# A change to a kernel

A Trainium2 kernel in raw Bass. Each change is traced through the code before it is run; then its result is given, and at the end why.

## The inputs

The reference program's inputs, by name, type and shape:

~~~text
x: float32 [8, 512, 512]
condB_theta: float32 [8]
condB_phi: float32 [8]
condB_t: float32 [8]
condB_safetyscore: float32 [8]
condB_gatescore: float32 [8]
L1_cond_W1: float32 [128, 512]
L1_cond_b1: float32 [512]
L1_cond_W2: float32 [512, 512]
L1_cond_b2: float32 [512]
L1_cond_Wsc: float32 [512, 512]
L1_cond_bsc: float32 [512]
L1_cond_Wsh: float32 [512, 512]
L1_cond_bsh: float32 [512]
L1_cond_gamma: float32 [512, 512]
L1_cond_beta: float32 [512, 512]
L1_cond_W_in: float32 [512, 512]
L1_cond_b_in: float32 [512]
L1_cond_W_out: float32 [512, 512]
L1_cond_b_out: float32 [512]
L2_cond_U: float32 [512, 32]
L2_cond_V: float32 [512, 32]
L2_cond_safety_bias: float32 [512]
L2_cond_gate_w1: float32 [128, 512]
L2_cond_gate_b1: float32 [128]
L2_cond_gate_w2: float32 [1, 128]
L2_cond_gate_b2: float32 [1]
L2_cond_resp_w: float32 [512, 32]
L2_cond_resp_b: float32 [512]
L3_cond_Wq: float32 [512, 512]
L3_cond_bq: float32 [512]
L3_cond_Wk: float32 [512, 512]
L3_cond_bk: float32 [512]
L3_cond_Wv: float32 [512, 512]
L3_cond_bv: float32 [512]
L3_cond_Wo: float32 [512, 512]
L3_cond_bo: float32 [512]
L3_cond_W1: float32 [512, 2048]
L3_cond_b1: float32 [2048]
L3_cond_W2: float32 [2048, 512]
L3_cond_b2: float32 [512]
L3_cond_gamma1: float32 [512]
L3_cond_beta1: float32 [512]
L3_cond_gamma2: float32 [512]
L3_cond_beta2: float32 [512]
~~~

## The kernel

This version passes the check below. Parts that the changes do not touch are left out, as marked.

~~~python
import itertools
import collections
import math
from contextlib import ExitStack
import numpy as np
import concourse.bass as bass
import concourse.mybir as mybir
from concourse.alu_op_type import AluOpType as ALU
F32 = mybir.dt.float32
F32R = mybir.dt.float32r
ACT = mybir.ActivationFunctionType
P = 128
B, S, D = 8, 512, 512
J = D // P
T = S // P
H, DH = 16, 32
HG = P // DH
G = H // HG
# ... lines 19 to 21 left out
LN_EPS = 1e-5
# ... lines 23 to 41 left out
N_SMALLS = _n
CT, ST_, NST, CP, SP_, NSP, SCALE, SHIFT = 0, 1, 2, 3, 4, 5, 6, 6 + J
# ... lines 44 to 46 left out
def small(smalls, name, col=None):
    at, width = SMALL_AT[name]
    return smalls[:, at:at + width] if col is None else smalls[:, at + col:at + col + 1]
def aligned(address):
    return -(-address // 32) * 32
# ... lines 52 to 60 left out
def steps(*functions):
    return collections.namedtuple("Steps", [f.__name__ for f in functions])(*functions)
SEQ = [(0, 0)] + [block for b in range(B) for block in ([(0, b + 1)] if b + 1 < B else []) + [(1, b)]]
# ... lines 64 to 68 left out
BANK_OF = [u % 6 if u < SIX else 1 + u % 5 for u in range(J * len(SEQ))]
# ... lines 70 to 74 left out
def modulation_engines(nc, ctx, io, keep, psum):
    smalls, ident, pa = keep["smalls"], keep["ident"], keep["pa"]
    sb = keep["beside"]
    def sem(name):
        return nc.alloc_semaphore("a_" + name)
# ... lines 80 to 98 left out
    nmean, var, inv = sb("nmean", [P, 2 * B]), sb("var", [P, 2 * B]), sb("inv", [P, 2 * B])
# ... lines 100 to 116 left out
    lo_set, var_set = sem("lo_set"), sem("var_set")
    product, biased, result = sem("product"), sem("biased"), sem("result")
    gs_full, gs_set, gs_row, gs_root, gs_norms, gs_square, gs_scaled, gs_cut_a, gs_cut, gs_cut_out = (
        sem("gs_" + n) for n in ("full", "set", "row", "root", "norms", "square", "scaled", "cut_a", "cut", "cut_out"))
    bank = lambda u: psum[:, BANK_OF[u], :]
    stat_bank, gs_bank = psum[:, 6, :], psum[:, 7, :]
    t_bank = lambda k: psum[:, 2 + k, :]
    def freed(eng, u):
        st, b = SEQ[u // J]
# ... lines 126 to 201 left out
        def gs_columns(count=1):
# ... lines 203 to 205 left out
    def vector(dve):
# ... lines 207 to 221 left out
        def gs_step(count=1):
# ... lines 223 to 239 left out
        def mean(n):
# ... lines 241 to 243 left out
        def centre(n, *halves):
            st, b = SEQ[n]
            src = z[n % ZSLOTS] if st else x[b % XSLOTS]
            dve.wait_ge(nmean_set, n + 1)
            if st:
                dve.wait_ge(squared, n + 1)
            else:
                dve.wait_ge(rotated, 2 * b + 2)
            for half in halves or (0, 1):
                at = slice(2 * half, 2 * half + 2)
                if n == 0:
                    dve.wait_ge(gamma_ld[half], 16)
                dve.scalar_tensor_tensor(flat(z[n % ZSLOTS][:, at, :]), flat(src[:, at, :]), nmean[:, n:n + 1],
                                         flat(keep["gamma_t"][:, at, :]), ALU.add, ALU.mult).then_inc(centred, 1)
# ... lines 258 to 323 left out
    def scalar(act):
# ... lines 325 to 333 left out
        def squares(n):
            st, b = SEQ[n]
            act.wait_ge(nmean_set, n + 1)
            if st == 0:
                act.wait_ge(rotated, 2 * b + 2)
            else:
                act.wait_ge(biased, J * (b + 1))
            act.activation(junk, flat(z[n % ZSLOTS] if st else x[b % XSLOTS]), ACT.Square, bias=nmean[:, n:n + 1],
                           accum_out=ssq[:, n:n + 1]).then_inc(squared, 1)
        def silu_high(n, j):
# ... lines 344 to 347 left out
            act.activation(zs, zs, ACT.Silu, bias=pa[:, b, SHIFT + j:SHIFT + j + 1],
                           scale=pa[:, b, SCALE + j:SCALE + j + 1]).then_inc(silu, 1)
# ... lines 350 to 353 left out
        def bias(b, jo):
# ... lines 355 to 380 left out
    def tensor(pe):
        def mean(n):
            st, b = SEQ[n]
# ... lines 384 to 406 left out
        def half_product(n, jo, half):
            st, u = SEQ[n][0], J * n + jo
# ... lines 409 to 461 left out
    return {"sync": sync, "gpsimd": gpsimd, "vector": vector, "scalar": scalar, "tensor": tensor, "result": result,
            "stored": stored, "freed": freed, "multiplied": multiplied, "all_shifted": all_shifted, "layered": layered, "ident_made": ident_made, "small_ld": small_ld, "var_full": var_full, "gs_set": gs_set,
            "gs_norms": gs_norms, "gs_cut_out": gs_cut_out, "norms": norms}
# ... lines 465 to 470 stand in the diff
WIDTH = P * T * (T + 1) // 2
# ... lines 472 to 484 stand in the diff
    ("tin", 0, 3), ("tb", 0, 0), ("tb", 0, 1), ("tb", 0, 2), ("tb", 0, 3), ("q", 0, 0), ("k", 0, 0), ("v", 0, 0),
    ("pt", 1, 0), ("v", 0, 1), ("p", 1, 0), ("q", 0, 1), ("k", 0, 1), ("st", 1, 0), ("st", 1, 1), ("st", 1, 2),
    ("st", 1, 3), ("q", 0, 2), ("k", 0, 2), ("tin", 1, 0), ("tin", 1, 1), ("tin", 1, 2), ("tin", 1, 3), ("v", 0, 3),
    ("v", 0, 2), ("q", 0, 3), ("k", 0, 3), ("tb", 1, 0), ("tb", 1, 1), ("tb", 1, 2), ("tb", 1, 3), ("q", 1, 0), ("k", 1, 0),
    ("pt", 2, 0), ("p", 2, 0),
# ... lines 490 to 506 left out
def attention_engines(nc, ctx, io, keep, psum, modulation):
    smalls, ident, pb, pooled = keep["smalls"], keep["ident"], keep["pb"], keep["pooled"]
    def sb(name, shape, dt=F32):
        return ctx.enter_context(nc.sbuf_tensor("b_" + name, shape, dt))
    def sem(name):
        return ctx.enter_context(nc.semaphore("b_" + name))
# ... lines 513 to 519 left out
    qk, tok, x = keep["samples"][:, 0, :, :], keep["samples"][:, 1, :, :], keep["tokens"]
    first, first_d = keep["raw"][:, 4, :, :], keep["raw"][:, 5, :, :]
    d_out, v_other = keep["result"][:, 0::2, :], keep["result"][:, 1::2, :]
    xh, xl = keep["normed"][:, 0:J, :], keep["normed"][:, J:2 * J, :]
# ... lines 524 to 535 left out
    mask = sb("mask", [P, S])
    mx = [sb(f"mx{k}", [P, HG, T]) for k in range(2)]
    max_hi, max_lo = (keep["maxima"][DH * k:DH * k + 2 * T, :] for k in range(2))
    sums, logs = [sb(f"sums{k}", [P, HG, T]) for k in range(2)], sb("logs", [P, HG, T])
# ... lines 540 to 545 stand in the diff
    by_tile = lambda a: a.rearrange("p (t k) -> p t k", t=T)
    tokens_of = lambda b: x if b == AFTER else tok
# ... lines 548 to 557 left out
    bias = tuple(small(smalls, n) for n in ("bq", "bk", "bv"))
# ... lines 559 to 563 left out
    row_made, mask_made = sem("row_made"), sem("mask_made")
    x_ld, x2_st, d_st, sample_ld = sem("x_ld"), sem("x2_st"), keep["d_st"], keep["sample_ld"]
    stack_ld = [sem(f"stack_ld{h}") for h in range(HG)]
    pj_full, pj_act, pj_dve = sem("pj_full"), sem("pj_act"), sem("pj_dve")
# ... lines 568 to 570 left out
    v_done, log_set, shift_set = sem("v_done"), sem("log_set"), sem("shift_set")
# ... lines 572 to 577 stand in the diff
    ctx_bank = psum[:, 1, :]
    max_out = ctx_bank[0:2 * T, 0:P]
    def wait_full(eng, name):
        eng.wait_ge(pj_full, PJ[name] + 1)
    def wait_taken(eng, name):
        who, count = PJ_TAKEN[PJ[name]]
        eng.wait_ge({"act": pj_act, "dve": pj_dve}[who], count)
    def wait_context(eng, n, j):
        eng.wait_ge(v_done, T * n + CTX_ORDER.index(j) + 1)
# ... lines 587 to 592 stand in the diff
        def constants():
# ... lines 594 to 603 left out
        def stack_rows(n, heads):
# ... lines 605 to 607 left out
            for h in heads:
                for row, (a, step) in enumerate(((1, 1), (0, 2), (1, 2))):
                    sp.dma_start(stack[n % 2][row * DH:(row + 1) * DH, 2 * h:2 * h + 2, :].bitcast(F32),
                                 qk[h * DH:(h + 1) * DH, a:a + step + 1:step, :]).then_inc(stack_ld[h], 16)
# ... lines 612 to 617 left out
        def steered_out(b):
            wait_taken(sp, ("st", b, J - 1))
# ... lines 620 to 626 stand in the diff
                sp.wait_ge(modulation["stored"][0], 16 * 2)
            sp.dma_start(x[:], sample_at(io["x1"], b)).then_inc(x_ld, 16)
        def attention_out(b, j):
            wait_taken(sp, ("wo", b, j))
            sp.dma_start(sample_at(io["d"], b)[:, j, :], d_out[:, j % 2, :]).then_inc(d_st[j % 2], 16)
        def first_after():
            wait_full(sp, ("v", B - 1, V_TILES[1][-1]))
# ... lines 634 to 637 left out
        def slots():
            for n in STEADY:
# ... lines 640 to 644 left out
                max_rows(n - 1, 1)
# ... lines 646 to 666 stand in the diff
                wait_full(pool, ("k", b - 1, G - 1))
                wait_full(pool, ("v", b - 1, V_TILES[1][-1]))
            pool.tensor_copy(by_tile(xh[:, j, :]), scaled(b, j)).then_inc(xh_set, 1)
            pool.wait_ge(xh_set, J * b + j + 1)
            pool.tensor_tensor(by_tile(xl[:, j, :]), scaled(b, j), by_tile(xh[:, j, :].bitcast(F32)), ALU.subtract).then_inc(xl_set, 1)
        def stacked_ones():
            wait_full(pool, ("q", 0, 0))
            for k in range(2):
                pool.memset(stack[k][3 * DH:3 * DH + 2, 1::2, :].bitcast(F32), 1.0).then_inc(mask_made, 1)
        def cut_later(n, half):
# ... lines 677 to 681 left out
        def mask_and_low():
# ... lines 683 to 691 left out
        def slots():
            for n in STEADY:
                b, g = divmod(n, G)
# ... lines 695 to 705 stand in the diff
            dve.memset(psb[3 * R:3 * R + 2, :].bitcast(F32), 1.0).then_inc(row_made, 1)
            dve.tensor_scalar(half_b2[:], small(smalls, "gate_b2"), 0.5, None, ALU.mult)
            dve.tensor_scalar(gate_w2[:], ident[:], 0.0, small(smalls, "gate_w2"), ALU.mult, ALU.add).then_inc(gate_dve, 1)
# ... lines 709 to 774 left out
        def max_unit(n, u):
            h, tiles = u // len(U_TILES), U_TILES[u % len(U_TILES)]
            if (n, u) == (0, 0):
                dve.wait_ge(mask_made, 2)
            if n >= 2 and u == 0:
                dve.wait_ge(e_act, exps_until(n - 2, UNITS - 1))
            dve.wait_ge(s_full, UNITS * n + u + 1)
            at = 0
            for t in tiles:
                width = P * (t + 1)
                got = sc(n, u)[:, at:at + width]
                last = dve.tensor_tensor_reduce(got, got, mask[:, S - width:S], -INV_SQRT_DH, -2.0 * MASKED, ALU.add, ALU.min,
                                                mx[n % 2][:, h, t:t + 1])
                at += width
            last.then_inc(s_dve, 1)
# ... lines 790 to 805 left out
        def values_out(b, t):
            wait_full(dve, ("v", b, t))
            if b == 1 and t in V_TILES[0]:
                dve.wait_ge(modulation["stored"][3], 16 * 2)
            if b and t in V_TILES[1]:
                wait_context(dve, G * b - 1, t)
            if b > 1 and t in V_TILES[0]:
                wait_context(dve, G * (b - 1) - 1, t)
            dve.tensor_copy(v_at(b, t), pj(("v", b, t))).then_inc(pj_dve, 1)
# ... lines 815 to 820 left out
            dve.tensor_scalar(d_out[:, j % 2, :], pj(("wo", b, j)), small(smalls, "bo", j), None, ALU.add).then_inc(pj_dve, 1)
# ... lines 822 to 826 left out
        def p_low(b):
# ... lines 828 to 830 left out
            dve.tensor_tensor(psb[R:2 * R, :], pj(("p", b, 0))[R:2 * R, :], psb[R:2 * R, :].bitcast(F32),
                              ALU.subtract).then_inc(pj_dve, 1)
        def steered(b, j):
            wait_full(dve, ("st", b, j))
            dve.scalar_tensor_tensor(x[:, j, :], pj(("st", b, j)), pb[:, b, STRENGTH:STRENGTH + 1], x[:, j, :], ALU.mult,
                                     ALU.add).then_inc(pj_dve, 1)
# ... lines 837 to 849 stand in the diff
        def shift_rows(n, half):
            dve.wait_ge(log_set, 2 * n + half + 1)
            both = two_heads(mx[n % 2], half)
            dve.tensor_tensor(both, both, two_heads(logs, half), ALU.subtract).then_inc(shift_set, 1)
        def ctx_low(n):
            dve.wait_ge(ch_set, n + 1)
            dve.scalar_tensor_tensor(low_at(n), ctx_bank, bias[2][:, n % G:n % G + 1], high_at(n).bitcast(F32), ALU.add,
                                     ALU.subtract).then_inc(cl_set, 1)
        def wo_low(j):
            dve.wait_ge(w_hi_set, j + 1)
            dve.tensor_tensor(w_lo["wo"][:, j, :], wo_raw[:, j, :], w_hi["wo"][:, j, :].bitcast(F32), ALU.subtract).then_inc(w_lo_set, 1)
# ... lines 861 to 865 left out
        def first_steps(n, b):
# ... lines 867 to 891 left out
            values_out(b, 1)
# ... lines 893 to 931 stand in the diff
            qk_out(n + 1, 0)
            shift_rows(n, 0)
            qk_out(n + 1, 1)
# ... lines 935 to 959 left out
        both = (first_steps, last_steps)
        def slots():
# ... lines 962 to 965 left out
    def scalar(act):
# ... lines 967 to 982 left out
        def gate_hidden(half):
            act.wait_ge(gate_full, 2 * half + 1)
            act.activation(gate_h[:, halves[half]], gate_bank(half)[:, halves[half]], ACT.Relu, bias=small(smalls, "gate_b1"),
                           scale=1.0 / S).then_inc(gate_act, 1)
        def gate_out(half):
            act.wait_ge(gate_full, 2 * half + 2)
            act.activation(strength[:, halves[half]], gate_bank(half)[:, B + B // 2 * half:B + B // 2 * (half + 1)], ACT.Tanh, bias=half_b2[:],
                           scale=0.5).then_inc(gate_act, 1)
        def exponentials(n, u):
            h, tiles = u // len(U_TILES), U_TILES[u % len(U_TILES)]
            if n >= 2 and u == 0:
                act.wait_ge(log_set, 2 * (n - 1))
            act.wait_ge(s_dve, UNITS * n + u + 1)
            at = 0
            for t in tiles:
                width = P * (t + 1)
                act.activation(sc(n, u)[:, at:at + width], sc(n, u)[:, at:at + width], ACT.Exp,
                               bias=mx[n % 2][:, h, t:t + 1], scale=-1.0, accum_out=sums[n % 2][:, h, t:t + 1]).then_inc(e_act, 1)
                at += width
        def exponentials_by_key(n, u):
            h, tiles = u // len(K_TILES), K_TILES[u % len(K_TILES)]
            at, width = KEYS_AT[tiles[0]], sum(S - P * j for j in tiles)
            if n >= 2 and u == 0:
                wait_context(act, n - 2, CTX_ORDER[-1])
            if (n, u) == (0, 0):
                modulation["multiplied"](act, 2 * B - 1)
            act.wait_ge(k_full, UNITS * n + u + 1)
            act.activation(exps[n % 2][:, h, at:at + width], by_key(n, u)[:, 0:width], ACT.Exp, scale=INV_SQRT_DH).then_inc(k_act, 1)
        def tokens_out(b, t):
            if t == 0 and not b:
                act.wait_ge(modulation["stored"][1], 16 * 2)
# ... lines 1014 to 1020 stand in the diff
            act.activation(tokens_of(b)[:, t, :], pj(("tin", b, t)), ACT.Copy).then_inc(pj_act, 1)
        def scale_back(b, j):
            gamma, beta = ("gamma1", "beta1") if b < AFTER else ("gamma2", "beta2")
# ... lines 1024 to 1029 stand in the diff
        def p_high(b):
            wait_full(act, ("p", b, 0))
            act.activation(psb[0:3 * R, :], pj(("p", b, 0))[0:3 * R, :], ACT.Copy).then_inc(p_hi, 1)
        def log_sums(n, half):
# ... lines 1034 to 1036 left out
            act.activation(two_heads(logs, half), two_heads(sums[n % 2], half), ACT.Ln).then_inc(log_set, 1)
# ... lines 1038 to 1051 left out
        def first_steps(n, b):
# ... lines 1053 to 1071 left out
            for k in range(6, 10):
# ... lines 1073 to 1080 stand in the diff
            exponentials(n + 1, 1)
            log_sums(n, 1)
# ... lines 1083 to 1117 stand in the diff
            exponentials_by_key(n - 1, 2)
# ... lines 1119 to 1126 stand in the diff
            exponentials_by_key(n - 1, 5)
# ... lines 1128 to 1134 stand in the diff
            exponentials(n, 11)
# ... lines 1136 to 1165 left out
        both = (first_steps, last_steps)
        def slots():
# ... lines 1168 to 1171 left out
    def tensor(pe):
        def claim(name):
            k = PJ[name]
            if k >= 2:
                who, count = PJ_TAKEN[k - 2]
                pe.wait_ge({"act": pj_act, "dve": pj_dve}[who], count)
            return pj(name)
# ... lines 1179 to 1208 left out
        def tokens_in(b, t):
            if t == 0:
                if b == AFTER:
                    pe.wait_ge(mid_set, J)
                else:
                    wait_taken(pe, ("st", b, J - 1))
            src, out = first if b == AFTER else x, claim(("tin", b, t))
            for j in range(J):
                last = pe.transpose(out[:, j * P:(j + 1) * P], src[:, j, t * P:(t + 1) * P], ident[:])
# ... lines 1218 to 1228 stand in the diff
            if (g, m) == (0, 0):
                pe.wait_ge(xl_set, J * b + j + 1)
# ... lines 1231 to 1234 left out
            if j == J - 1:
                last.then_inc(pj_full, 1)
# ... lines 1237 to 1355 left out
        def first_steps(n, b):
# ... lines 1357 to 1400 left out
            maxima(n, 0)
# ... lines 1402 to 1409 stand in the diff
            qk_piece(b, 2, 0)
            score(n + 1, 1)
            qk_piece(b, 2, 1)
            score(n + 1, 2)
# ... lines 1414 to 1419 stand in the diff
            score(n + 1, 5)
# ... lines 1421 to 1431 left out
            context(n - 1, 3)
# ... lines 1433 to 1448 stand in the diff
            score_by_key(n, 8)
# ... lines 1450 to 1455 stand in the diff
            score_by_key(n, 11)
            for k in range(1, 4):
                v_piece(b, 2, k)
# ... lines 1459 to 1465 stand in the diff
            score(n, 3)
# ... lines 1467 to 1480 left out
            context(n - 2, 3)
# ... lines 1482 to 1492 stand in the diff
                wo_piece(b - 1, k)
            score_by_key(n - 1, 6)
# ... lines 1495 to 1501 stand in the diff
            wo_piece(b - 1, 5)
# ... lines 1503 to 1552 left out
        both = (first_steps, last_steps)
        def slots():
# ... lines 1555 to 1574 left out
    def wait_first(eng):
        eng.wait_ge(xl_set, J * (B + 1))
    def wait_projected(eng):
        wait_full(eng, ("k", B - 1, G - 1))
    def wait_split(eng):
        eng.wait_ge(xl_set, J * B)
    def wait_stacked(eng):
        wait_stack(eng, GROUPS - 1, range(HG))
# ... lines 1583 to 1589 stand in the diff
X11, T1, T2, T3, T4, X22, X21 = range(FACTORS)
PRODUCTS = {1: (A11, X11), 6: (S2, T2), 7: (S3, T3), 4: (A22, T4), 5: (S1, T1), 2: (A12, X21), 3: (S4, X22)}
PRODUCT_AT = {k: n for n, k in enumerate(PRODUCTS)}
# ... lines 1593 to 1606 left out
def feed_forward_engines(nc, ctx, io, keep, psum, attention):
    smalls, ident, pb, late = keep["smalls"], keep["ident"], keep["pb"], keep["late"]
    st, mv, var, rstd = (attention[n] for n in ("st", "mv", "var", "rstd"))
    def sem(name):
        return ctx.enter_context(nc.semaphore("c_" + name))
# ... lines 1612 to 1618 left out
    x, d, tok, base = keep["raw"][:, 4, :, :], keep["raw"][:, 5, :, :], keep["tokens"], keep["result"]
# ... lines 1620 to 1633 left out
    beside_1 = late("h1", [P, 2 * FACTORS, S], F32R, H1)
    units = [lambda n: keep["normed"][:, n, :] if n < 2 * J else beside_0[:, n - 2 * J, :], lambda n: beside_1[:, n, :]]
    unit = lambda b, i, part: units[b % 2](2 * i + part)
# ... lines 1637 to 1644 stand in the diff
    added, summed, biased, gated = sem("added"), sem("summed"), sem("biased"), sem("gated")
    given_ld, factor_sum, factor_hi, factor_lo = sem("given_ld"), sem("factor_sum"), sem("factor_hi"), sem("factor_lo")
    factor_st, factor_ld = ([sem(f"factor_{n}{k}") for k in range(count)] for n, count in (("st", 2), ("ld", RING)))
# ... lines 1648 to 1683 left out
    def sync(sp):
# ... lines 1685 to 1697 left out
        def sample_in(b):
            sp.wait_ge(base_set, J * b)
            for s in range(2):
                sp.wait_ge(keep["d_st"][s], 16 * 2 * (b + 1))
            sp.dma_start(x, sample_at(io["x2"], b)).then_inc(x_ld, 16)
            sp.dma_start(d, sample_at(io["d"], b)).then_inc(x_ld, 16)
# ... lines 1704 to 1739 left out
        return steps(first_weights, second_weights, sample_in, pair_in, factors_in, factors_out, sample_out, samples)
    def gpsimd(pool):
        for b in range(B):
            for j in range(J):
# ... lines 1744 to 1750 stand in the diff
    def vector(dve):
        def w1_low(c):
            dve.wait_ge(w1_hi_set, c + 1)
            dve.tensor_tensor(chunk(w1_lo, c), chunk(w1_raw, c), chunk(w1_hi, c).bitcast(F32), ALU.subtract).then_inc(w1_lo_set, 1)
        def w2_low(m):
            dve.wait_ge(w2_hi_set, m + 1)
            dve.tensor_tensor(w2_row(w2_lo, m), w2_row(w2_raw, m), w2_row(w2_hi, m).bitcast(F32), ALU.subtract).then_inc(w2_lo_set, 1)
# ... lines 1758 to 1781 left out
        def add_attention(b):
            dve.wait_ge(x_ld, 32 * b)
            for j in range(J):
                dve.tensor_tensor(x[:, j, :], x[:, j, :], d[:, j, :], ALU.add).then_inc(mid_set, 1)
        def start_result(b):
            if b == 0:
                for s in range(2):
                    dve.wait_ge(keep["d_st"][s], 16 * 2 * B)
                attention["contexts"](dve)
# ... lines 1791 to 1797 stand in the diff
        def statistics(b, t):
            if b == 1:
                dve.wait_ge(tok_set, t + 1)
# ... lines 1801 to 1807 stand in the diff
            for t in range(T):
                dve.tensor_scalar(tok[:, t, :], tok[:, t, :], mv[:, t, 0:1], rstd[:, t:t + 1], ALU.subtract,
                                  ALU.mult).then_inc(normed, 1)
        def centre(b):
            dve.wait_ge(tback_full, J + 2 * (b - 2) + 1)
            for j in range(J):
                dve.tensor_tensor(tok[:, j, :], x[:, j, :], turn(0), ALU.subtract).then_inc(normed, 1)
        def normalise(b):
            dve.wait_ge(tback_full, J + 2 * (b - 1))
            for j in range(J):
                dve.wait_ge(normed, T + 2 * J * (b - 2) + j + 1)
                dve.tensor_tensor(tok[:, j, :], tok[:, j, :], turn(1), ALU.mult).then_inc(normed, 1)
# ... lines 1820 to 1834 left out
        def split(n):
            k = n % 2
            if n >= 2:
                dve.wait_ge(added, n - 1)
            dve.wait_ge(act_hi_set, n + 1)
            dve.tensor_tensor(act_lo[k], act_f[:], act_hi[k].bitcast(F32), ALU.subtract).then_inc(act_lo_set, 1)
# ... lines 1841 to 1931 left out
    def scalar(act):
# ... lines 1933 to 1957 left out
        def tokens(t):
# ... lines 1959 to 1962 left out
        def scale(b, j):
# ... lines 1964 to 2038 left out
        return steps(w1_high, w2_high, factor_high, tokens, scale, block_high, gelu, copy_first, pair_high, samples)
# ... lines 2040 to 2046 stand in the diff
                    pe.wait_ge(h_set, J)
                else:
                    pe.wait_ge(normed, T + 2 * J * (b - 2))
            if t >= 2:
# ... lines 2051 to 2057 stand in the diff
        def back(j):
            if j == 0:
                pe.wait_ge(normed, T)
            if j >= 2:
                pe.wait_ge(h_set, j - 1)
            for t in range(T):
# ... lines 2064 to 2070 stand in the diff
            pe.wait_ge(rstd_set, b)
            for t in range(T):
                last = pe.transpose(turn(1)[:, t * P:(t + 1) * P], rstd[:, t:t + 1].to_broadcast([P, P]), ident[:])
# ... lines 2074 to 2302 left out
def gpsimd_head(mod, att):
# ... lines 2304 to 2349 left out
    att.mask_and_low()
# ... lines 2351 to 2356 stand in the diff
    for k in range(4):
        att.split(1, k)
    att.cut_later(1, 0)
    att.cut_later(1, 1)
# ... lines 2361 to 3989 left out
def build(nc, io):
    with ExitStack() as ctx:
        def sb(name, shape, dt=F32):
            return ctx.enter_context(nc.sbuf_tensor("k_" + name, shape, dt))
        psum = ctx.enter_context(nc.psum_tensor("psum", [P, 8, 512], F32))
        early_smalls = aligned(nc.sbuf_base)
        smalls = sb("smalls", [P, N_SMALLS])
        at = aligned(nc.sbuf_base)
        weights = sb("weights", [P, 6, J, D], F32R)
        raw = nc.alloc_sbuf_tensor_at("k_raw", [P, 6, J, D], F32, offset=at)
        keep = {
# ... lines 4001 to 4011 stand in the diff
            keep["stack"].append(sb(f"stack{n}", [P, 2 * HG, S], F32R))
            keep["stack_f"].append(nc.alloc_sbuf_tensor_at(f"k_stack_f{n}", [P, 2 * HG, S], F32, offset=at))
# ... lines 4014 to 4019 stand in the diff
            for n, shape in (("pa", [P, B, N_PA]), ("pooled", [P, B, J]),
                             ("gs_x", [P, 2, R, J]), ("gs_state", [2 * R, 2, R]), ("gs_gram", [2 * R, R]), ("gs_inv", [2 * R, R])):
                keep[n] = middle.enter_context(nc.sbuf_tensor("k_" + n, shape, F32))
            late = aligned(nc.sbuf_base)
            middle.enter_context(nc.sbuf_tensor("k_late", [P, LATE // 4], F32))
# ... lines 4025 to 4039 left out
            attention = attention_engines(nc, middle, io, keep, psum, modulation)
# ... lines 4041 to 4082 left out
def kernel(**inputs):
# ... lines 4084 to 4087 left out
    io = {n: nc.dram_tensor("in_" + n, a.shape, mybir.dt.from_np(a.dtype), kind="ExternalInput").ap()
          for n, a in arrays.items()}
    shape = (B, P, J, S)
    for n in ("x1", "x2", "d"):
        io[n] = nc.dram_tensor(n, shape, F32, kind="Internal").ap()
    io["w1_factors"] = nc.dram_tensor("w1_factors", (HALF, P, FACTORS * 4 * P), F32, kind="Internal").ap()
    io["out"] = nc.dram_tensor("out", shape, F32, kind="ExternalOutput").ap()
# ... lines 4095 to 4097 left out
~~~

## The check

Each version is built for the chip and then run in the instruction-level simulator with its race detector on. The run must end, and the outputs must be finite and agree with the reference within bounds. A version can fail by a data race, a semaphore race, a deadlock, NaN or inf, wrong values, a read of memory that it has not written, or a refusal by the build. The simulator fills memory that was never written with NaN and refuses most reads of bytes that still belong to an earlier tile.

## Change 1, to the kernel above

~~~diff
--- before.py
+++ after.py
@@ -465,6 +465,8 @@
 GROUPS = G * B
 STEADY = range(G, GROUPS - 2)
 AFTER = B
+SPREAD = range(2, B)
+TURNED_AT = {b: k for k, b in enumerate(b for b in range(B + 1) if b not in SPREAD)}
 U_TILES = ((T - 1,), (T - 2, 0), (1,))
 K_TILES = ((0,), (1, T - 1), (2,))
 UNITS = HG * len(U_TILES)
@@ -472,13 +474,12 @@
 KEYS_AT = {0: 0, 1: S, 3: 2 * S - P, 2: 2 * S}
 CTX_ORDER = (0, 1, 3, 2)
 V_TILES = ((0, 1), (3, 2))
-TAKEN_BY = {"st": "dve", "q": "dve", "k": "dve", "v": "dve", "wo": "dve", "p": "dve", "tin": "act", "tb": "act", "pt": "act"}
+TAKEN_BY = {"st": "dve", "q": "dve", "k": "dve", "v": "dve", "wo": "dve", "p": "dve", "mean": "dve", "var": "dve", "tin": "act", "tb": "act", "pt": "act"}
 BANK_ORDER = (
     (("q", 0, 1), ("k", 0, 1), ("st", 1, 0), ("v", 0, 0), ("st", 1, 1), ("st", 1, 2), ("st", 1, 3), ("v", 0, 1),
-     ("tin", 1, 0), ("q", 0, 2), ("k", 0, 2), ("tin", 1, 1), ("tin", 1, 2), ("tin", 1, 3), ("v", 0, 3),
+     ("q", 0, 2), ("mean", 1, 0), ("k", 0, 2), ("v", 0, 3), ("var", 1, 0),
      ("v", 0, 2)),
-    (("tb", 1, 0), ("q", 0, 3), ("k", 0, 3), ("tb", 1, 1), ("tb", 1, 2), ("wo", -1, 0), ("tb", 1, 3),
-     ("wo", -1, 1), ("q", 1, 0), ("k", 1, 0), ("wo", -1, 2), ("wo", -1, 3), ("pt", 2, 0), ("p", 2, 0)),
+    (("q", 0, 3), ("k", 0, 3), ("wo", -1, 0), ("wo", -1, 1), ("q", 1, 0), ("k", 1, 0), ("wo", -1, 2), ("wo", -1, 3), ("pt", 2, 0), ("p", 2, 0)),
 )
 HEAD_USES = (
     ("p", 0, 0), ("st", 0, 0), ("st", 0, 1), ("st", 0, 2), ("st", 0, 3), ("tin", 0, 0), ("tin", 0, 1), ("tin", 0, 2),
@@ -540,6 +541,8 @@
     two_heads = lambda a, half: a[:, 2 * half:2 * half + 2, :]
     st, mv = sb("st", [P, T, 6]), sb("mv", [P, T, 2])
     var, rstd = sb("var", [P, T]), sb("rstd", [P, T])
+    sums_r, squares_r = keep["token_sums"], keep["square_sums"]
+    mean_of, eps = sb("mean_of", [P, P], F32R), sb("eps", [P, 1])
     gate_h = sb("gate_h", [P, B])
     strength, mod, half_b2 = sb("strength", [P, B]), sb("mod", [P, B]), sb("half_b2", [P, 1])
     halves = (slice(0, B // 2), slice(B // 2, B))
@@ -572,6 +575,7 @@
     ch_set, cl_set, qk_hi, p_hi = sem("ch_set"), sem("cl_set"), sem("qk_hi"), sem("p_hi")
     mid_set, stat_set, mv_set, var_set, rstd_set = sem("mid_set"), sem("stat_set"), sem("mv_set"), sem("var_set"), sem("rstd_set")
     normed, xh_set, xl_set = sem("normed"), sem("xh_set"), sem("xl_set")
+    mean_sums, mean_out, mean_act = sem("mean_sums"), sem("mean_out"), sem("mean_act")
     pj = lambda name: psum[:, 7 * (PJ[name] % 2), :]
     sc = lambda n, u: psum[:, 2 + (UNITS * n + u) % 3, :]
     by_key = lambda n, u: psum[:, 5 + u % 2, :]
@@ -587,6 +591,14 @@
     def wait_stack(eng, n, heads):
         for h in heads:
             eng.wait_ge(stack_ld[h], 16 * 3 * (n + 1))
+    def wait_sums(eng, b, count):
+        eng.wait_ge(mean_sums, 10 * SPREAD.index(b) + count)
+    def wait_spread(eng, b, count):
+        eng.wait_ge(mean_out, 9 * SPREAD.index(b) + count)
+    def wait_squares(eng, b, count):
+        eng.wait_ge(mean_act, 10 * SPREAD.index(b) + count)
+    def wait_normalised(eng, b, count=J):
+        wait_spread(eng, b, J + 1 + count)
     def wait_cut(eng, n):
         eng.wait_ge(cut, 2 * T * (n + 1))
     def sync(sp):
@@ -620,7 +632,10 @@
             sp.dma_start(sample_at(io["x2"], b), x[:]).then_inc(x2_st, 16)
         def sample_in(b):
             if b:
-                wait_full(sp, ("tin", b - 1, T - 1))
+                if b - 1 in SPREAD:
+                    wait_normalised(sp, b - 1)
+                else:
+                    wait_full(sp, ("tin", b - 1, T - 1))
                 sp.wait_ge(x2_st, 16 * b)
                 sp.wait_ge(modulation["stored"][b % XSLOTS], 16 * (b // XSLOTS + 1))
             else:
@@ -646,21 +661,57 @@
                 stack_rows(n + 1, (0, 1))
                 if g == 0 and b + 1 < B:
                     steered_out(b + 1)
-                if g == 1 and b + 2 < B:
-                    sample_in(b + 2)
                 if g == 3:
                     attention_out(b - 1, 2)
                 max_rows(n, 0)
                 if g == 2:
                     attention_out(b - 1, 0)
                 stack_rows(n + 1, (2, 3))
+                if g == 2 and b + 2 < B:
+                    sample_in(b + 2)
         return steps(constants, wo_in, stack_rows, max_rows, steered_out, sample_in, attention_out, first_after, slots)
     def gpsimd(pool):
         def prepare_rstd(b):
-            pool.wait_ge(mv_set, T * (b + 1))
+            k = TURNED_AT[b] + 1
+            pool.wait_ge(mv_set, T * k)
             pool.tensor_scalar(var[:], mv[:, :, 1], LN_EPS, None, ALU.add).then_inc(var_set, 1)
-            pool.wait_ge(var_set, b + 1)
+            pool.wait_ge(var_set, k)
             pool.tensor_tensor(rstd[:], var[:], keep["minus_half"][:], ALU.pow).then_inc(rstd_set, 1)
+        def mean_constants():
+            pool.wait_ge(mask_made, 4)
+            pool.memset(eps[:], LN_EPS).then_inc(mask_made, 1)
+            pool.memset(mean_of[:].bitcast(F32), 1.0 / D).then_inc(mask_made, 1)
+        def sample_sum(b):
+            wait_taken(pool, ("st", b, 1))
+            pool.wait_ge(xl_set, J * b)
+            pool.tensor_tensor(tok[:, 0, :], x[:, 0, :], x[:, 1, :], ALU.add).then_inc(mean_sums, 1)
+            for j in (2, 3):
+                wait_taken(pool, ("st", b, j))
+                wait_sums(pool, b, j - 1)
+                pool.tensor_tensor(tok[:, 0, :], tok[:, 0, :], x[:, j, :], ALU.add).then_inc(mean_sums, 1)
+            wait_sums(pool, b, 3)
+            pool.tensor_copy(sums_r[:, 0, :], tok[:, 0, :]).then_inc(mean_sums, 1)
+            wait_sums(pool, b, 4)
+            pool.tensor_tensor(sums_r[:, 1, :], tok[:, 0, :], sums_r[:, 0, :].bitcast(F32), ALU.subtract).then_inc(mean_sums, 1)
+        def square_sum(b):
+            wait_squares(pool, b, 2)
+            pool.tensor_tensor(x[:, 0, :], x[:, 0, :], x[:, 1, :], ALU.add).then_inc(mean_sums, 1)
+            for j in (2, 3):
+                wait_squares(pool, b, j + 1)
+                wait_sums(pool, b, 4 + j)
+                pool.tensor_tensor(x[:, 0, :], x[:, 0, :], x[:, j, :], ALU.add).then_inc(mean_sums, 1)
+            wait_sums(pool, b, 8)
+            pool.tensor_copy(squares_r[:, 0, :], x[:, 0, :]).then_inc(mean_sums, 1)
+            wait_sums(pool, b, 9)
+            pool.tensor_tensor(squares_r[:, 1, :], x[:, 0, :], squares_r[:, 0, :].bitcast(F32), ALU.subtract).then_inc(mean_sums, 1)
+        def split_spread(b, j):
+            wait_squares(pool, b, J + 2 + j + 1)
+            if j == 0:
+                wait_full(pool, ("k", b - 1, G - 1))
+                wait_full(pool, ("v", b - 1, V_TILES[1][-1]))
+            pool.tensor_copy(xh[:, j, :], tok[:, j, :]).then_inc(xh_set, 1)
+            pool.wait_ge(xh_set, J * b + j + 1)
+            pool.tensor_tensor(xl[:, j, :], tok[:, j, :], xh[:, j, :].bitcast(F32), ALU.subtract).then_inc(xl_set, 1)
         def split(b, j):
             wait_taken(pool, ("tb", b, j))
             if b and j == 0:
@@ -695,11 +746,13 @@
                 cut_later(n - 2, 1)
                 if g == 2 and b + 1 < B:
                     for j in range(J):
-                        split(b + 1, j)
+                        split_spread(b + 1, j)
                 cut_later(n - 1, 0)
+                if g == 0 and b + 1 < B:
+                    sample_sum(b + 1)
                 if g == 1 and b + 1 < B:
-                    prepare_rstd(b + 1)
-        return steps(prepare_rstd, split, stacked_ones, cut_later, mask_and_low, slots)
+                    square_sum(b + 1)
+        return steps(prepare_rstd, mean_constants, split, stacked_ones, cut_later, mask_and_low, slots)
     def vector(dve):
         def gate_constants():
             dve.wait_ge(modulation["ident_made"], 5)
@@ -837,13 +890,28 @@
         def statistics(b, t):
             wait_taken(dve, ("tin", b, t))
             dve.bn_stats(st[:, t, :], tokens_of(b)[:, t, :]).then_inc(stat_set, 1)
-            dve.wait_ge(stat_set, T * b + t + 1)
+            dve.wait_ge(stat_set, T * TURNED_AT[b] + t + 1)
             dve.bn_aggr(mv[:, t, :], st[:, t, :]).then_inc(mv_set, 1)
         def normalise(b, t):
             if t == 0:
-                dve.wait_ge(rstd_set, b + 1)
+                dve.wait_ge(rstd_set, TURNED_AT[b] + 1)
             dve.tensor_scalar(tokens_of(b)[:, t, :], tokens_of(b)[:, t, :], mv[:, t, 0:1], rstd[:, t:t + 1], ALU.subtract,
                               ALU.mult).then_inc(normed, 1)
+        def centre(b, j):
+            wait_full(dve, ("mean", b, 0))
+            dve.tensor_tensor(tok[:, j, :], x[:, j, :], pj(("mean", b, 0)), ALU.subtract).then_inc(
+                mean_out if j < J - 1 else pj_dve, 1)
+        def refine(b):
+            bank, y, step = pj(("var", b, 0)), x[:, 3, :], x[:, 0, :]
+            wait_squares(dve, b, J + 2)
+            dve.scalar_tensor_tensor(step, bank, LN_EPS, y, ALU.add, ALU.mult).then_inc(pj_dve, 1)
+            wait_taken(dve, ("var", b, 0))
+            dve.scalar_tensor_tensor(step, step, -0.5, y, ALU.mult, ALU.mult).then_inc(mean_out, 1)
+            wait_spread(dve, b, J)
+            dve.scalar_tensor_tensor(step, step, 1.5, y, ALU.add, ALU.mult).then_inc(mean_out, 1)
+        def multiply(b, j):
+            wait_spread(dve, b, J + 1)
+            dve.tensor_tensor(tok[:, j, :], tok[:, j, :], x[:, 0, :], ALU.mult).then_inc(mean_out, 1)
         def qk_out(n, m):
             qk_high(*divmod(n, G), m)
             qk_low(*divmod(n, G), m)
@@ -893,39 +961,43 @@
             max_unit(n, 11)
             for k in range(3):
                 max_unit(n + 1, k)
+            shift_rows(n, 1)
+            max_unit(n + 1, 3)
+            qk_out(n + 2, 0)
+            max_unit(n + 1, 4)
             if b + 1 < B:
-                statistics(b + 1, 0)
-            shift_rows(n, 1)
-            for k in range(3, 6):
-                max_unit(n + 1, k)
+                centre(b + 1, 0)
+                centre(b + 1, 1)
+            max_unit(n + 1, 5)
             maxima_out(n, 1)
+            if b + 1 < B:
+                centre(b + 1, 2)
+                centre(b + 1, 3)
             max_unit(n + 1, 6)
             max_unit(n + 1, 7)
             shift_rows(n + 1, 0)
-            qk_out(n + 2, 0)
             qk_out(n + 2, 1)
             max_unit(n + 1, 8)
             max_unit(n + 1, 9)
-            if b + 1 < B:
-                for k in range(1, 4):
-                    statistics(b + 1, k)
             ctx_low(n - 1)
             max_unit(n + 1, 10)
             maxima_out(n + 1, 0)
-            if b + 1 < B:
-                normalise(b + 1, 0)
-                normalise(b + 1, 1)
+            values_out(b, 3)
             max_unit(n + 1, 11)
             if b + 1 < B:
-                normalise(b + 1, 2)
-                normalise(b + 1, 3)
-            values_out(b, 3)
+                refine(b + 1)
         def last_steps(n, b):
             values_out(b, 2)
             max_unit(n, 0)
             shift_rows(n - 1, 1)
-            for k in range(1, 5):
-                max_unit(n, k)
+            multiply(b + 1, 0)
+            max_unit(n, 1)
+            multiply(b + 1, 1)
+            max_unit(n, 2)
+            multiply(b + 1, 2)
+            max_unit(n, 3)
+            multiply(b + 1, 3)
+            max_unit(n, 4)
             maxima_out(n - 1, 1)
             for k in range(5, 8):
                 max_unit(n, k)
@@ -1014,7 +1086,7 @@
             if t == 0 and b:
                 if b == AFTER:
                     act.wait_ge(x2_st, 16 * B)
-                    wait_full(act, ("tin", B - 1, T - 1))
+                    wait_normalised(act, B - 1)
                 else:
                     act.wait_ge(xl_set, J * b)
             wait_full(act, ("tin", b, t))
@@ -1024,6 +1096,26 @@
             wait_full(act, ("tb", b, j))
             act.activation(scaled(b, j), by_tile(pj(("tb", b, j))), ACT.Identity, bias=small(smalls, beta, j),
                            scale=small(smalls, gamma, j)).then_inc(pj_act, 1)
+        def squares(b, j):
+            if j < J - 1:
+                wait_spread(act, b, j + 1)
+            else:
+                wait_taken(act, ("mean", b, 0))
+            if j == 0:
+                act.wait_ge(x2_st, 16 * (b + 1))
+            act.activation(x[:, j, :], tok[:, j, :], ACT.Square).then_inc(mean_act, 1)
+        def rough_rstd(b):
+            y = x[:, 3, :]
+            wait_full(act, ("var", b, 0))
+            act.wait_ge(mask_made, 5)
+            wait_sums(act, b, 8)
+            act.activation(y, pj(("var", b, 0)), ACT.Ln, bias=eps[:]).then_inc(mean_act, 1)
+            wait_squares(act, b, J + 1)
+            act.activation(y, y, ACT.Exp, scale=-0.5).then_inc(mean_act, 1)
+        def scale_spread(b, j):
+            wait_normalised(act, b, j + 1)
+            act.activation(tok[:, j, :], tok[:, j, :], ACT.Identity, bias=small(smalls, "beta1", j),
+                           scale=small(smalls, "gamma1", j)).then_inc(mean_act, 1)
         def p_parts(b):
             wait_full(act, ("pt", b, 0))
             act.activation(parts[:], pj(("pt", b, 0)), ACT.Copy).then_inc(pj_act, 1)
@@ -1073,8 +1165,6 @@
                 exponentials_by_key(n - 1, k)
             exponentials(n, 9)
             exponentials(n, 10)
-            if b + 1 < B:
-                tokens_out(b + 1, 0)
             exponentials_by_key(n - 1, 10)
             exponentials(n, 11)
             exponentials(n + 1, 0)
@@ -1083,35 +1173,46 @@
             exponentials(n + 1, 2)
             exponentials_by_key(n - 1, 11)
             exponentials_by_key(n, 0)
-            for k in range(3, 6):
-                exponentials(n + 1, k)
+            exponentials(n + 1, 3)
+            exponentials(n + 1, 4)
             exponentials_by_key(n, 1)
+            exponentials(n + 1, 5)
+            if b + 1 < B:
+                squares(b + 1, 0)
+                squares(b + 1, 1)
+                squares(b + 1, 2)
             log_sums(n + 1, 0)
             exponentials(n + 1, 6)
+            if b + 1 < B:
+                squares(b + 1, 3)
             exponentials(n + 1, 7)
-            for k in range(2, 5):
+            for k in range(2, 6):
                 exponentials_by_key(n, k)
-            if b + 1 < B:
-                tokens_out(b + 1, 1)
-            exponentials_by_key(n, 5)
-            if b + 1 < B:
-                tokens_out(b + 1, 2)
-                tokens_out(b + 1, 3)
             ctx_high(n - 1)
             exponentials_by_key(n, 6)
             exponentials(n + 1, 8)
             exponentials_by_key(n, 7)
             exponentials(n + 1, 9)
-            for k in range(8, 11):
-                exponentials_by_key(n, k)
+            exponentials_by_key(n, 8)
+            exponentials_by_key(n, 9)
+            if b + 1 < B:
+                rough_rstd(b + 1)
+            exponentials_by_key(n, 10)
             exponentials(n + 1, 10)
         def last_steps(n, b):
             exponentials(n - 1, 11)
             exponentials_by_key(n - 2, 11)
             log_sums(n - 1, 1)
-            scale_back(b + 1, 0)
-            for k in range(6):
-                exponentials(n, k)
+            exponentials(n, 0)
+            exponentials(n, 1)
+            exponentials(n, 2)
+            scale_spread(b + 1, 0)
+            exponentials(n, 3)
+            scale_spread(b + 1, 1)
+            exponentials(n, 4)
+            scale_spread(b + 1, 2)
+            exponentials(n, 5)
+            scale_spread(b + 1, 3)
             exponentials_by_key(n - 1, 0)
             exponentials_by_key(n - 1, 1)
             exponentials(n, 6)
@@ -1119,8 +1220,6 @@
             log_sums(n, 0)
             exponentials(n, 7)
             exponentials_by_key(n - 1, 3)
-            scale_back(b + 1, 1)
-            scale_back(b + 1, 2)
             exponentials_by_key(n - 1, 4)
             ctx_high(n - 2)
             exponentials(n, 8)
@@ -1128,7 +1227,6 @@
             exponentials(n, 9)
             exponentials_by_key(n - 1, 6)
             exponentials_by_key(n - 1, 7)
-            scale_back(b + 1, 3)
             exponentials(n, 10)
             exponentials_by_key(n - 1, 8)
             exponentials_by_key(n - 1, 9)
@@ -1218,11 +1316,23 @@
             last.then_inc(pj_full, 1)
         def tokens_back(b, j):
             if j == 0:
-                pe.wait_ge(normed, T * (b + 1))
+                pe.wait_ge(normed, T * (TURNED_AT[b] + 1))
             out = claim(("tb", b, j))
             for t in range(T):
                 last = pe.transpose(out[:, t * P:(t + 1) * P], tokens_of(b)[:, t, j * P:(j + 1) * P], ident[:])
             last.then_inc(pj_full, 1)
+        def mean_product(b):
+            if b == SPREAD[0]:
+                pe.wait_ge(mask_made, 6)
+            wait_sums(pe, b, 5)
+            out = claim(("mean", b, 0))
+            pe.matmul(out, mean_of[:], sums_r[:, 0, :], start=True, stop=False)
+            pe.matmul(out, mean_of[:], sums_r[:, 1, :], start=False, stop=True).then_inc(pj_full, 1)
+        def variance_product(b):
+            wait_sums(pe, b, 10)
+            out = claim(("var", b, 0))
+            pe.matmul(out, mean_of[:], squares_r[:, 0, :], start=True, stop=False)
+            pe.matmul(out, mean_of[:], squares_r[:, 1, :], start=False, stop=True).then_inc(pj_full, 1)
         def qk_piece(b, g, part):
             m, j = part // J, part % J
             name, w, at = ("qk"[m], b, g), ("wq", "wk")[m], slice(g * P, (g + 1) * P)
@@ -1402,8 +1512,6 @@
             score(n, 11)
             for k in range(4):
                 v_piece(b, 1, k)
-            if b + 1 < B:
-                tokens_in(b + 1, 0)
             score(n + 1, 0)
             score_by_key(n - 1, 10)
             score_by_key(n - 1, 11)
@@ -1414,6 +1522,8 @@
             qk_piece(b, 2, 2)
             score(n + 1, 3)
             qk_piece(b, 2, 3)
+            if b + 1 < B:
+                mean_product(b + 1)
             score_by_key(n, 0)
             score(n + 1, 4)
             qk_piece(b, 2, 4)
@@ -1433,16 +1543,10 @@
             context(n - 1, 2)
             score_by_key(n, 4)
             score(n + 1, 8)
-            if b + 1 < B:
-                tokens_in(b + 1, 1)
             score(n + 1, 9)
             score_by_key(n, 5)
-            if b + 1 < B:
-                tokens_in(b + 1, 2)
             score_by_key(n, 6)
             score(n + 1, 10)
-            if b + 1 < B:
-                tokens_in(b + 1, 3)
             score_by_key(n, 7)
             for k in range(3):
                 v_piece(b, 3, k)
@@ -1450,6 +1554,8 @@
             v_piece(b, 3, 3)
             maxima(n + 1, 0)
             score_by_key(n, 9)
+            if b + 1 < B:
+                variance_product(b + 1)
             v_piece(b, 2, 0)
             score_by_key(n, 10)
             score(n + 1, 11)
@@ -1459,7 +1565,6 @@
         def last_steps(n, b):
             score(n, 0)
             score(n, 1)
-            tokens_back(b + 1, 0)
             score(n, 2)
             for k in range(4):
                 qk_piece(b, 3, k)
@@ -1482,11 +1587,9 @@
             context(n - 2, 2)
             score_by_key(n - 1, 3)
             score(n, 8)
-            tokens_back(b + 1, 1)
             score(n, 9)
             score_by_key(n - 1, 4)
             score_by_key(n - 1, 5)
-            tokens_back(b + 1, 2)
             wo_piece(b - 1, 0)
             score(n, 10)
             for k in range(1, 4):
@@ -1495,7 +1598,6 @@
             score(n, 11)
             maxima(n, 0)
             score_by_key(n - 1, 7)
-            tokens_back(b + 1, 3)
             wo_piece(b - 1, 4)
             score_by_key(n - 1, 8)
             score(n + 1, 0)
@@ -1583,7 +1685,7 @@
     return {"sync": sync, "gpsimd": gpsimd, "vector": vector, "scalar": scalar, "tensor": tensor, "units": wait_units,
             "exponentials": wait_exponentials, "used": wait_used, "by_key": wait_by_key, "contexts": wait_contexts,
             "contexts_out": wait_contexts_out, "results": wait_results, "results_taken": wait_results_taken, "first": wait_first,
-            "projected": wait_projected, "mask": mask, "split": wait_split, "stacked": wait_stacked, "st": st, "mv": mv, "var": var, "rstd": rstd}
+            "projected": wait_projected, "mask": mask, "split": wait_split, "stacked": wait_stacked, "mid_set": mid_set, "stat_set": stat_set, "mv_set": mv_set, "st": st, "mv": mv, "var": var, "rstd": rstd}
 HALF = M // 2
 FACTORS = 7
 A11, A12, A22, S4, S1, S2, S3 = range(FACTORS)
@@ -1637,8 +1739,9 @@
     w1_ld, w2_ld = [sem(f"w1_ld{n}") for n in range(2)], [sem(f"w2_ld{n}") for n in range(J)]
     w1_hi_set, w1_lo_set, w2_hi_set, w2_lo_set = sem("w1_hi_set"), sem("w1_lo_set"), sem("w2_hi_set"), sem("w2_lo_set")
     x_ld, out_st = sem("x_ld"), sem("out_st")
-    mid_set, base_set = sem("mid_set"), sem("base_set")
-    tin_full, tok_set, stat_set, mv_set = sem("tin_full"), sem("tok_set"), sem("stat_set"), sem("mv_set")
+    mid_set, base_set = attention["mid_set"], sem("base_set")
+    tin_full, tok_set, stat_set, mv_set = sem("tin_full"), sem("tok_set"), attention["stat_set"], attention["mv_set"]
+    before = T * len(TURNED_AT)
     var_set, rstd_set, normed, tback_full = sem("var_set"), sem("rstd_set"), sem("normed"), sem("tback_full")
     h_set, sum_set, h_hi_set, h_lo_set = sem("h_set"), sem("sum_set"), sem("h_hi_set"), sem("h_lo_set")
     hidden_full, gelu_set, act_hi_set, act_lo_set = sem("hidden_full"), sem("gelu_set"), sem("act_hi_set"), sem("act_lo_set")
@@ -1744,7 +1847,7 @@
                 pool.wait_ge(base_set, J * b + j + 1)
                 pool.tensor_scalar(base[:, j, :], base[:, j, :], pb[:, b, GB2 + j:GB2 + j + 1], None, ALU.add).then_inc(biased, 1)
             if b + 1 < B:
-                pool.wait_ge(mv_set, T * (b + 1))
+                pool.wait_ge(mv_set, before + T * (b + 1))
                 pool.tensor_scalar(var[:], mv[:, :, 1], LN_EPS, None, ALU.add).then_inc(var_set, 1)
                 pool.wait_ge(var_set, b + 1)
                 pool.tensor_tensor(rstd[:], var[:], keep["minus_half"][:], ALU.pow).then_inc(rstd_set, 1)
@@ -1791,7 +1894,7 @@
                 attention["results"](dve)
             else:
                 dve.wait_ge(out_st, 16 * J * b)
-                dve.wait_ge(mid_set, J * b)
+                dve.wait_ge(mid_set, J * (b + 1))
             for j in range(J):
                 dve.scalar_tensor_tensor(base[:, j, :], d[:, j, :], pb[:, b, GATE_1:GATE_1 + 1], x[:, j, :], ALU.mult,
                                          ALU.add).then_inc(base_set, 1)
@@ -1801,7 +1904,7 @@
             else:
                 dve.wait_ge(tin_full, T * (b - 1) + t + 1)
             dve.bn_stats(st[:, t, :], tok[:, t, :] if b == 1 else turn(t)).then_inc(stat_set, 1)
-            dve.wait_ge(stat_set, T * (b - 1) + t + 1)
+            dve.wait_ge(stat_set, before + T * (b - 1) + t + 1)
             dve.bn_aggr(mv[:, t, :], st[:, t, :]).then_inc(mv_set, 1)
         def normalise_first():
             dve.wait_ge(rstd_set, 1)
@@ -2040,7 +2143,7 @@
     def tensor(pe):
         def tokens(b, t):
             if t == 0:
-                pe.wait_ge(mid_set, J * b)
+                pe.wait_ge(mid_set, J * (b + 1))
                 if b == 1:
                     attention["results_taken"](pe)
                 elif b == 2:
@@ -2051,7 +2154,7 @@
                 if b == 1:
                     pe.wait_ge(tok_set, t - 1)
                 else:
-                    pe.wait_ge(stat_set, T * (b - 1) + t - 1)
+                    pe.wait_ge(stat_set, before + T * (b - 1) + t - 1)
             for j in range(J):
                 last = pe.transpose(turn(t)[:, j * P:(j + 1) * P], x[:, j, t * P:(t + 1) * P], ident[:])
             last.then_inc(tin_full, 1)
@@ -2064,7 +2167,7 @@
                 last = pe.transpose(turn(j)[:, t * P:(t + 1) * P], tok[:, t, j * P:(j + 1) * P], ident[:])
             last.then_inc(tback_full, 1)
         def spread(b):
-            pe.wait_ge(mv_set, T * b)
+            pe.wait_ge(mv_set, before + T * b)
             for t in range(T):
                 last = pe.transpose(turn(0)[:, t * P:(t + 1) * P], mv[:, t, 0:1].to_broadcast([P, P]), ident[:])
             last.then_inc(tback_full, 1)
@@ -2351,6 +2454,7 @@
     mod.deviation(15)
     att.prepare_rstd(0)
     att.stacked_ones()
+    att.mean_constants()
     att.prepare_rstd(1)
     att.cut_later(0, 0)
     att.cut_later(0, 1)
@@ -4001,11 +4105,13 @@
             "smalls": smalls, "maxima": nc.alloc_sbuf_tensor_at("k_maxima", [P, P], F32R, offset=early_smalls), "ident": sb("ident", [P, P]),
             "minus_half": sb("minus_half", [P, T]), "pb": sb("pb", [P, B, N_PB]),
             "weights": weights, "raw": raw,
-            "normed": sb("normed", [P, 2 * J, S], F32R), "tokens": sb("tokens", [P, J, S]), "result": sb("result", [P, J, S]),
+            "normed": sb("normed", [P, 2 * J, S], F32R), "tokens_at": aligned(nc.sbuf_base), "tokens": sb("tokens", [P, J, S]),
+            "result": sb("result", [P, J, S]),
             "d_st": [ctx.enter_context(nc.semaphore(f"d_st{n}")) for n in range(2)],
             "sample_ld": ctx.enter_context(nc.semaphore("sample_ld")),
             "w_ld": [ctx.enter_context(nc.semaphore(f"w_ld{n}")) for n in range(3)],
         }
+        keep["square_sums"] = nc.alloc_sbuf_tensor_at("k_square_sums", [P, 2, S], F32R, offset=keep["tokens_at"] + 4 * S)
         keep["stack"], keep["stack_f"] = [], []
         for n in range(2):
             at = aligned(nc.sbuf_base)
@@ -4014,6 +4120,7 @@
         at = aligned(nc.sbuf_base)
         keep["samples"] = sb("samples", [P, 2, J, S])
         keep["w2_first"] = nc.alloc_sbuf_tensor_at("k_w2_first", [P, 2, J, D], F32R, offset=at)
+        keep["token_sums"] = nc.alloc_sbuf_tensor_at("k_token_sums", [P, 2, S], F32R, offset=at + 4 * (J + 1) * S)
         keep["early"] = nc.alloc_sbuf_tensor_at("k_early", [P, S], F32, offset=aligned(nc.sbuf_base))
         keep["ch_last"] = nc.alloc_sbuf_tensor_at("k_ch_last", [P, S], F32R, offset=aligned(nc.sbuf_base))
         with ExitStack() as middle:
~~~

### Trace

1. Hunks in order.
 - `SPREAD`, `TURNED_AT`: samples 2..7 take a new layer-norm path; samples 0, 1 and 8 keep the transposing one, with indices 0, 1, 2.
 - `TAKEN_BY`, `BANK_ORDER`: `mean` and `var` join the projection banks 0/7 and are taken by DVE; `tin` and `tb` leave the steady lists.
 - Buffers `mean_of`, `eps` (b_ space), `sums_r`, `squares_r` (aliases); semaphores `mean_sums`, `mean_out`, `mean_act`; four wait helpers.
 - SP: `sample_in` has a new wait and moves from g=1 to g=2.
 - Pool: `mean_constants`, `sample_sum`, `square_sum`, `split_spread`, slots.
 - DVE: `centre`, `refine`, `multiply`; `qk_out(n + 2, 0)` and `values_out(b, 3)` move.
 - ACT: `squares`, `rough_rstd`, `scale_spread`. PE: `mean_product`, `variance_product`, with transposes removed.
 - Feed-forward shares `mid_set`, `stat_set`, `mv_set`, with offset `before`.
 - Head call and the two aliases in `build`.

2. Aliases. `samples` is [P,2,4,512] F32 and `tok` is its second half, starting at 8192 bytes. `token_sums` begins at 4·5·512 = 10240, which is `tok[:,1]`, and is two rows long, so it covers `tok[:,1:3]`. `square_sums` begins one row past `tokens_at`, so it covers `x[:,1:3]`. The dict evaluates `tokens_at` after `normed` and before `tokens`, so the base is the right one. New space is 512 B plus a small column; the total cannot be formed.

3. Counts per sample. `mean_sums`: three adds, copy and subtract give 5, then the same in `square_sum`, 10 in all; the helper uses 10. `mean_out`: three centres, two refines and four multiplies give 9; the helper uses 9. `mean_act`: 4 squares, Ln, Exp and 4 scales give 10; the helper uses 10. Each semaphore has one incrementing engine. For b=2 the bases are 0; for b=4 they are 20, 18, 20; for b=7 they are 50, 45, 50.

4. Does `sample_sum` overwrite tokens still in use? `pool.wait_ge(xl_set, J * b)` with b=2 needs 8, so samples 0 and 1 are fully split; for b=7 it needs 28. Its inputs are guarded by `wait_taken(pool, ("st", b, j))`. Row 1 is written only after sum 3, and sum 3 does not read `tok[:,1]`. The low part goes to row 2 after sum 4.

5. `centre` overwrites `tok[:,1]` and `tok[:,2]`, which the mean matmuls read. `wait_full(dve, ("mean", b, 0))` follows both matmuls. The fourth centre increments `pj_dve`, so the bank stays claimed until its last read.

6. `squares` replaces `x` while the x2 store may still read it. `act.wait_ge(x2_st, 16 * (b + 1))` covers the store of sample b, and the per-j wait covers centre's read. `square_sum` reads rows 0 and 1 after `wait_squares(pool, b, 2)`, row 2 after 3, row 3 after 4. It writes rows 1 and 2 only after sum 8. `rough_rstd` overwrites row 3 after `wait_sums(act, b, 8)`, the sum that read row 3.

7. `refine` writes `x[:,0]`, still read by Pool's low subtraction unless ordered. `wait_squares(dve, b, J + 2)` follows ACT's `wait_full` of var, which follows PE's `wait_sums(pe, b, 10)`, so Pool is finished. The three operations give (v+eps)y, then -0.5·(v+eps)y², then (that+1.5)·y: one Newton step. Each dependent DVE operation has its own wait, needed because the Trainium skill's VectorE page says DRAIN does not protect a same-engine read-after-write. The rough value from Ln and Exp has a small relative error, which the step squares. The constant 1/512, summed over 128 partitions of a four-row sum, gives the mean over 512 features.

8. `multiply` overwrites `tok` after ACT squared it; the same wait for J+2 proves those reads ended. `scale_spread` waits for multiply j. Rows hold features on partitions, so `beta1` and `gamma1` column j are right. `split_spread` waits `J + 2 + j + 1`, the matching scale, and keeps the old waits on k and v for `xh`.

9. Bank order. PE makes q02 (parts 0..3), mean, k02, v03, var, v02, then q03, k03, matching the list. DVE takes `qk_out(n+2,0)`, centre 3, `qk_out(n+2,1)`, `values_out(b,3)`, the first refine operation, then `values_out(b,2)` in the next function. That is also the list order, so `PJ_TAKEN` counts name the right takes. `claim` of q03 waits for var to be taken; ACT's Ln read is already finished by then, through refine's wait. No two engines meet in a bank here.

10. Could the mean chain close a cycle? PE stops in `mean_product` before `score(n + 1, 4)`. Its bank needs v01 taken, and `values_out(b, 1)` is early on DVE. Pool's `sample_sum` needs the steered rows and the previous split, both earlier. DVE meets `centre` after `max_unit(n+1,4)`; PE issues that score right after the mean, and its bank needs only `exponentials(n+1,1)`. `squares` 0..2 wait for centre 2, behind `maxima_out(n, 1)`; the PE position of `maxima(n, 1)` is left out. The old DVE order required it before unit 6 was consumed; ACT has already issued exponentials 3..5.

11. Variance chain. PE waits after `score_by_key(n, 9)`; ACT waits after `exponentials_by_key(n, 9)`, so that input exists. `square_sum` is behind `cut_later(n, 0)`, whose body is left out; if it needs by-key exponentials of the first half, those are issued before `rough_rstd`. `values_out(b,3)` needs `context(n-1,3)`, earlier on PE, and v03, also earlier. `refine` comes after `max_unit(n+1,11)`, whose score follows v02's first piece; v02's claim needs v03 taken, before that unit. No cycle in printed lines.

12. Last half. DVE multiplies between units 0..4 while ACT scales after exponentials 2..5; each scale's multiply needs only scores already issued. `split_spread` stalls Pool after `cut_later(n-2,1)`, and its k03 wait needs PE only. `sample_in` for b+2 now waits for all multiplies of b+1, the last reads of `x`; the load precedes the steering of slot g=0. It stands after `stack_rows(n+1,(2,3))`, so those rows are not held back. For b=7, `last_steps` does not run in STEADY (4..29), so the unguarded `multiply(b + 1, ...)` never reaches sample 8.

13. `qk_out(n + 2, 0)` moves before unit 4. Its waits are left out. If it needs stack rows n+1 copied, those need `max_rows(n, 0)` and by-key products of n-1, both ahead on their queues. This does not close on a printed line, but no later producer is visible.

14. Constants. `mask_and_low` precedes; DVE waits 2 for the mask, `stacked_ones` adds 2, then eps is 5 and mean_of is 6. ACT waits 5 and PE 6. Pool touches only SBUF; each DVE operation has at most one tensor input in PSUM, as the Trainium skill's PSUM page requires; the matmul output is 512 fp32 columns, one bank.

15. Shared counts. TURNED_AT has three entries, so `before` = 12; attention makes 12 statistics. Feed-forward b=1, t=0 waits 13 and Pool's first wait is 16. `mid_set` ends attention at J=4, since PE waits J for AFTER; `add_attention(1)` brings 8 = J·2, and b=7 needs 32. `prepare_rstd(8)` waits mv 12, var 3; `normalise` waits rstd 3; `tokens_back` waits normed 12. All agree.

16. AFTER: `tokens_out(8, 0)` writes `x`, and `wait_normalised(act, B - 1)` replaces the vanished tin wait. Any further use of removed names would lie in lines left out.

17. Weighing: no fault stands in printed lines. The riskiest access is `squares_r` and `step` written over live `x`; `wait_sums(..., 8)` and refine's `wait_squares(dve, b, J + 2)` close it. The residual risk is a hidden wait or a cycle at the moved `qk_out`. The forecast is a pass.

Verdict before the run: it passes the check (chance of passing: 77 in 100).

### Result

The version passed the check. It also gave the right result on a Trainium2 chip.

## Why change 1 passed

A near version failed with a data race:

~~~text
RaceCondition: Serialization hazard (Pool instruction with Q7 core 0 writing SBUF partitions 96-111 then Pool instruction with Q7 core 6 writing SBUF partitions 96-111): the earlier instruction is Pool instruction #232 and engine Pool is only synchronized with Pool instructions through #230 when the current instruction issues; two Q7 cores both reading, or both writing, the same 16 SBUF partitions at the same time can corrupt data and hang the Pool engine (seen on trn2 hardware). Make the Pool engine wait for the earlier instruction's completion before it issues the current one.
Earlier instruction:
[cut]
~~~

From that version to this one:

~~~diff
--- before.py
+++ after.py
@@ -679,4 +679,5 @@
             pool.tensor_tensor(rstd[:], var[:], keep["minus_half"][:], ALU.pow).then_inc(rstd_set, 1)
         def mean_constants():
+            pool.wait_ge(mask_made, 4)
             pool.memset(eps[:], LN_EPS).then_inc(mask_made, 1)
             pool.memset(mean_of[:].bitcast(F32), 1.0 / D).then_inc(mask_made, 1)
~~~

The easiest place to break was in the Pool head, where `att.stacked_ones()` is followed directly by `att.mean_constants()`. The first writes `stack[k][3 * DH:3 * DH + 2, 1::2, :]`, which starts at partition 96. The second starts with `pool.memset(eps[:], LN_EPS)`, all 128 partitions from 0.

The message states the deciding rule: two Q7 cores must not both write, or both read, the same 16 partitions at once. Pool cores are counted from the operand's start partition. Core 0 therefore serves 96-111 in the stack memset, and core 6 serves them in the `eps` memset. The tensors share no bytes. The Trainium skill's GPSIMD page adds that consecutive Pool instructions are no barrier between cores.

The near version lacked only `pool.wait_ge(mask_made, 4)`. Its message has core 0 then core 6 writing 96-111, with the earlier instruction #232 and Pool synchronized only through #230. The pair is likely the second `stacked_ones` memset and the `eps` memset. The two stack memsets each increment `mask_made`, raising it from 2 to 4. The start value 2 is inferred, because the body of `mask_and_low` is left out. Waiting for 4 thus covers both memsets. `eps` and `mean_of` both start at partition 0, so each core keeps its own partitions between them.

The trace in hindsight. The deciding access was never examined. Step 14 counted "eps is 5 and mean_of is 6" correctly but did not mention `pool.wait_ge(mask_made, 4)` or the start partitions 96 and 0. Step 17 named the overwrite of `x` as riskiest instead.

Step 10 is false in "PE issues that score right after the mean": `score_by_key(n, 0)` stands between. Step 12 is false in "its k03 wait needs PE only": by step 9's bank order, k03's claim waits for v02, taken by DVE in `values_out(b,2)`.

Steps 10, 11, 13 and 16 rested partly on left-out lines. The passing run settles for this build the doubts about a cycle, the moved `qk_out` and leftover uses of removed names. The separate chip run gave the right result.

To carry over. When a Pool instruction is added next to one whose operand starts at another partition, check which Q7 core serves each 16 partitions in both. Find a Pool wait on the earlier instruction's completion, even when the tensors differ.
